# A change to a kernel

A Trainium2 kernel in raw Bass. Each change is traced through the code before it is run; then its result is given, and at the end why.

## The inputs

From the reference program:

~~~python
kernel_name = 'mk_adj_preln_d4_adj_r2_6800c9'
~~~

The reference program's inputs, by name, type and shape:

~~~text
x: float32 [64, 128, 128]
adj: float32 [64, 128, 128]
nodemask: float32 [64, 128]
L0_gnn_weight: float32 [5, 128, 128]
L0_gnn_w_ih: float32 [384, 128]
L0_gnn_w_hh: float32 [384, 128]
L0_gnn_b_ih: float32 [384]
L0_gnn_b_hh: float32 [384]
L1_gnn_theta: float32 [128, 128]
L1_gnn_W_h: float32 [128, 128]
L1_gnn_W_t: float32 [128, 128]
L1_gnn_b_t: float32 [128]
L2_gnn_W1: float32 [5, 128, 256]
L2_gnn_b1: float32 [5, 256]
L2_gnn_W2: float32 [5, 256, 128]
L2_gnn_b2: float32 [5, 128]
L2_gnn_fusion_w: float32 [5]
L3_gnn_W: float32 [128, 128]
L3_gnn_b: float32 [128]
~~~

## The kernel

This version passes the check below. Parts that the changes do not touch are left out, as marked.

~~~python
import concourse.bass as bass
from concourse import mybir
from contextlib import ExitStack
LN_EPS = 1e-5
QUAD = 4
QUADS = 4
LAYERS = 5
GROUP_RUNS = [[(0, 25)], [(0, 9)], [(0, 1), (9, 15)], [(6, 9), (12, 15)], [(3, 6), (9, 12)]]
GROUP_GRAPHS = [4, 8, 16, 16, 16]
ZONE = 25
def graph_stack(nc, x, adj, nodemask, conv_w, w_ih, w_hh, b_ih, b_hh, theta, W_h, W_t, b_t,
                W1, b1, W2, b2, fusion_w, W3, b3, out):
    f32, f32r = mybir.dt.float32, mybir.dt.float32r
    ALU, ACT, AX = mybir.AluOpType, mybir.ActivationFunctionType, mybir.AxisListType
    B, N, D = x.shape
    RG = QUAD * QUADS
    HALF = RG // 2
    ROUNDS = B // RG
    STEPS = LAYERS * QUADS
    PRODUCED = STEPS + QUADS
    E = W1.shape[2]
    EH = E // 128
    NG = len(GROUP_RUNS)
    SIZE = [sum(b - a for a, b in runs) for runs in GROUP_RUNS]
    TILES = [(g, t * G, G, G * SIZE[g]) for g, G in enumerate(GROUP_GRAPHS) for t in range(RG // G)]
    TILES.sort(key=lambda tile: tile[1] + tile[2])
    NT = len(TILES)
    ctx = ExitStack()
    with ctx:
        ctx.enter_context(nc.allow_non_contiguous_dma("small transposed loads at the start"))
        def sb(name, shape, dt=f32):
            return ctx.enter_context(nc.sbuf_tensor(name, shape, dt))
        ident = sb("ident", [128, 128])
        neg_half, neg_one, eps_ln, eps_deg = (sb(n, [128, RG]) for n in ("neg_half", "neg_one", "eps_ln", "eps_deg"))
        top_ones = sb("top_ones", [128, 128])
        gmask = [sb(f"gmask{g}", [128, GROUP_GRAPHS[g]]) for g in range(NG)]
        mask_nat = sb("mask_nat", [B, 128])
        w3T = sb("w3T", [128, 128])
        mask_all = sb("mask_all", [128, B])
        whh_hi, whh_lo = sb("whh_hi", [128, 3, 128], f32r), sb("whh_lo", [128, 3, 128], f32r)
        wc_hi, wc_lo = sb("wc_hi", [128, LAYERS, 384], f32r), sb("wc_lo", [128, LAYERS, 384], f32r)
        bih, bhh, brz = sb("bih", [128, 3]), sb("bhh", [128, 3]), sb("brz", [128, 2])
        brz2 = sb("brz2", [128, 2])
        wl1 = sb("wl1", [128, 384])
        bt_bc, b3_bc = sb("bt_bc", [128, 128]), sb("b3_bc", [128, 128])
        w1_sb, w2_sb = sb("w1_sb", [128, NG, E]), sb("w2_sb", [128, NG, EH, 128])
        b1_sb, b2_sb = sb("b1_sb", [128, NG, EH]), sb("b2_sb", [128, NG])
        fw, fmax, fexp, fsum, finv, fshare = (sb(n, [128, NG if n in ("fw", "fexp", "fshare") else 1])
                                              for n in ("fw", "fmax", "fexp", "fsum", "finv", "fshare"))
        x_in = sb("x_in", [128, RG, 128])
        adj_in = sb("adj_in", [128, RG, 128])
        x_res = sb("x_res", [128, RG, 128])
        edge = sb("edge", [128, RG, 128])
        adjT = sb("adjT", [128, RG, 128])
        adjTI = sb("adjTI", [128, RG, 128])
# ... lines 56 to 67 left out
        hT = sb("hT", [128, RG, 128])
# ... lines 69 to 82 left out
        blocks0, blocks = sb("blocks0", [128, NT, 128]), sb("blocks", [128, NT, 128])
        normT = sb("normT", [128, NT, 128])
        packed = sb("packed", [128, NT, 128])
        sup1 = sb("sup1", [128, 2, E])
        hid = sb("hid", [128, 2, EH, 128])
        sup2 = sb("sup2", [128, 2, 128])
        conv2 = sb("conv2", [128, 2, 128])
        fused = sb("fused", [128, ZONE, RG])
        y = [hT[:, q * QUAD:(q + 1) * QUAD, :] for q in range(QUADS)]
        scaled = [packed[:, 4 * i:4 * i + QUAD, :] for i in range(2)]
        bank = [ctx.enter_context(nc.psum_tensor(f"bank{i}", [128, 512], f32)) for i in range(2)]
        quad_bank = ctx.enter_context(nc.psum_tensor("quad_bank", [128, 4, 512], f32))
        bank += [quad_bank[:, i, :] for i in range(4)]
        bank += [ctx.enter_context(nc.psum_tensor(f"bank{i}", [128, 512], f32)) for i in (6, 7)]
        T_BANK, G_BANK, R_BANK, Z_BANK, H_BANK, I_BANK, A_BANK, B_BANK = bank
        sem = {n: ctx.enter_context(nc.semaphore(n)) for n in (
            "weights_loaded", "late_weights_loaded", "x_loaded", "adj_loaded", "rows_loaded", "stored",
            "x_res_loaded", "adj_in_free", "rows_free", "pe_passed", "dve_passed",
            "cleared", "consts", "dve_setup", "dve_turns", "w_turned", "w_turned_read", "wc_made", "wc_hi_made", "setup_done", "fexp_done",
            "mask_round", "degs", "degs_eps", "norm1_ready", "dis_ready", "norms", "adj_turned", "adjT_ready", "adjTI_made",
            "adjT_scaled", "adjTI_scaled", "edge_ready",
            "group_sum", "group_safe", "group_pow", "blocks_half", "blocks_ready",
            "blocks_turned", "normT_ready",
            "h_new", "h_hi_new", "h_lo_new", "h_turned", "hn_ready", "g_made", "g_hi_ready",
            "g_lo_ready", "gates_r", "gates_h", "hb_ready", "gates_n", "gates_z", "r_ready", "z_ready",
            "rh_ready", "pre_ready", "n_ready", "hd_ready", "zd_ready",
# ... lines 109 to 115 left out
        for L in range(4):
            for n in ("stats", "mv", "var", "pow", "rstd", "xn", "turned", "h"):
                sem[f"ln{L}_{n}"] = ctx.enter_context(nc.semaphore(f"ln{L}_{n}"))
        def cols(q):
            return slice(q * QUAD, (q + 1) * QUAD)
        def per_graph(t, q):
            return t[:, cols(q)].unsqueeze(2).to_broadcast([128, QUAD, 128])
        def per_quad(t):
            return t[:].unsqueeze(1).to_broadcast([128, QUAD, 128])
        def quad(t):
            return t.rearrange("p (b d) -> p b d", b=QUAD)
        def turns(stages, units=QUADS):
            def turn_of(turn):
                for n in reversed(range(len(stages))):
                    if 0 <= turn - n < units and stages[n]:
                        stages[n](turn - n)
            return [lambda turn=turn: turn_of(turn) for turn in range(units + len(stages) - 1)]
        def pipelined(stages, units=QUADS):
            for turn in turns(stages, units):
                turn()
        def middle_layers(second_layer, turn_zone, grouped):
            begun = {ENDS: (), ENDS + 1: (0,), ENDS + 2: (1,), ENDS + 3: range(2, len(grouped))}
            for t in range(3, ENDS + QUADS):
                second_layer[t]()
                if t >= ENDS:
                    if turn_zone:
                        turn_zone(t - ENDS)
                    for u in begun[t]:
                        grouped[u]()
        def both(first, second):
            def work():
                first()
                second()
            return work
        def pause(engine, passed):
            engine.sem_inc(sem[passed], 1)
        def snap(engine, value):
            return value if isinstance(value, int) else engine.snap(value)
        def every_round(engine, work):
            work(0, False, True)
            with engine.Fori(1, ROUNDS - 1) as r:
                work(r, True, True)
            work(ROUNDS - 1, True, False)
# ... lines 159 to 163 left out
        LAST_LAYER_STEPS = 15
        ENDS = 7
        N_EARLY, N_LATE = 8, 13
# ... lines 167 to 170 left out
        def _(sp):
            def load_adjacency(r):
                for b in range(0, RG, HALF):
                    sp.dma_start(adj_in[:, b:b + HALF], adj[bass.ds(r * RG + b, HALF)].rearrange("b n m -> n b m")
                                 ).then_inc(sem["adj_loaded"], 16)
            def load_rows(r):
                for g, t, ra, ca in row_loads:
                    G, runs = GROUP_GRAPHS[g], GROUP_RUNS[g]
                    n0 = sum(b - a for a, b in runs[:ra])
                    m0 = sum(b - a for a, b in runs[:ca])
                    (na, nb), (ma, mb) = runs[ra], runs[ca]
                    sp.dma_start(rows[g][n0 * G:(n0 + nb - na) * G, t, m0:m0 + mb - ma],
                                 adj[bass.ds(r * RG + t * G, G), na:nb, ma:mb].rearrange("b n m -> n b m")
                                 ).then_inc(sem["rows_loaded"], 16)
            def load_x(r):
                for b in range(0, RG, HALF):
                    sp.dma_start(x_in[:, b:b + HALF], x[bass.ds(r * RG + b, HALF)].rearrange("b n d -> n b d")
                                 ).then_inc(sem["x_loaded"], 16)
            load_x(0)
            w = sem["weights_loaded"]
# ... lines 191 to 200 left out
            w = sem["late_weights_loaded"]
# ... lines 202 to 210 left out
            def store_round(done):
                for q in range(QUADS):
                    sp.wait_ge(sem["out_ready"], done * QUADS + (q + 1 - QUADS))
                    sp.dma_start(out[bass.ds(done * RG + (q * QUAD - RG), QUAD)].rearrange("b n d -> n b d"),
                                 x_res[:, cols(q), :]).then_inc(sem["stored"], 16)
# ... lines 216 to 223 left out
                sp.wait_ge(sem["stored"], r * (16 * QUADS) + 16)
# ... lines 225 to 232 left out
            sp.wait_ge(sem["stored"], 16 + 16 * QUADS * ROUNDS)
        @block.tensor
        def _(pe):
            def turn_adjacency(r, q):
                dst = (A_BANK, B_BANK)[q % 2]
                pe.wait_ge(sem["adj_loaded"], r * 32 + 32)
                if q >= 2:
                    pe.wait_ge(sem["adjT_ready"], r * QUADS + q - 1)
                for j in range(QUAD):
                    last = nc.tensor.transpose(dst[:, j * 128:(j + 1) * 128], adj_in[:, q * QUAD + j, :], ident[:])
                last.then_inc(sem["adj_turned"], 1)
                if q == QUADS - 1:
                    pe.wait_ge(sem["adj_turned"], r * QUADS + QUADS)
                    pe.sem_inc(sem["adj_in_free"], 1)
            def turn_first_norm(r, q, after_adjacency=True):
                pe.wait_ge(sem["ln0_xn"], r * QUADS + q + 1)
                if q >= 2:
                    pe.wait_ge(sem["h_new"], r * PRODUCED + q - 1)
                elif after_adjacency:
                    pe.wait_ge(sem["adjT_ready"], r * QUADS + (QUADS - 1 + q))
                for j in range(QUAD):
                    last = nc.tensor.transpose((A_BANK, B_BANK)[q % 2][:, j * 128:(j + 1) * 128],
                                               xn0[:, q * QUAD + j, :], ident[:])
                last.then_inc(sem["ln0_turned"], 1)
            def turn_blocks(r, before):
                if before:
                    pe.wait_ge(sem["l3_scaled"], r * QUADS)
                pe.wait_ge(sem["adjT_ready"], r * QUADS + QUADS)
                pe.wait_ge(sem["blocks_ready"], r + 1)
                for k, (g, b0, G, n) in enumerate(TILES):
                    half, at = BLOCK_AT[k]
                    last = nc.tensor.transpose((A_BANK, B_BANK)[half][0:n, at:at + n], blocks[0:n, k, 0:n], ident[0:n, 0:n])
                last.then_inc(sem["blocks_turned"], 1)
            def turn_h(new, s):
                pe.wait_ge(sem["h_new"], new)
                for j in range(QUAD):
                    last = nc.tensor.transpose(T_BANK[:, j * 128:(j + 1) * 128], h[s][:, j * 128:(j + 1) * 128], ident[:])
                last.then_inc(sem["h_turned"], 1)
            def aggregate(step, s):
                pe.wait_ge(sem["hn_ready"], step + 1)
                for j in range(QUAD):
                    last = nc.tensor.matmul(G_BANK[:, j * 128:(j + 1) * 128], hn[s % 2][:, j, :],
                                            edge[:, s * QUAD + j, :], start=True, stop=True)
                last.then_inc(sem["g_made"], 1)
            def split_matmul(dst, w_hi, w_lo, m_hi, m_lo, start, stop):
                nc.tensor.matmul(dst[:], w_hi, m_hi, start=start, stop=False)
                nc.tensor.matmul(dst[:], w_lo, m_hi, start=False, stop=False)
                return nc.tensor.matmul(dst[:], w_hi, m_lo, start=False, stop=stop)
            def step_of(steps, new, n, following=True, middle=None):
# ... lines 282 to 296 left out
                ch, cl = wc_hi[:, layer, :], wc_lo[:, layer, :]
                split_matmul(R_BANK, ch[:, 0:128], cl[:, 0:128], g_hi[k][:], g_lo[k][:], False, True).then_inc(sem["gates_r"], 1)
                pe.wait_ge(sem["pre_ready"], steps + n + 1)
                split_matmul(I_BANK, ch[:, 256:384], cl[:, 256:384], g_hi[k][:], g_lo[k][:], True, True).then_inc(sem["gates_n"], 1)
                split_matmul(Z_BANK, ch[:, 128:256], cl[:, 128:256], g_hi[k][:], g_lo[k][:], False, True).then_inc(sem["gates_z"], 1)
            pe.wait_ge(sem["consts"], 1)
            pe.wait_ge(sem["weights_loaded"], 16 * N_EARLY)
            for i in range(3):
                nc.tensor.transpose(bank[2][:, i * 128:(i + 1) * 128], wih_nat[:, i, :], ident[:])
# ... lines 306 to 310 left out
            nc.tensor.transpose(bank[5][:, 128:256], w3_nat[:], ident[:])
            nc.tensor.transpose(bank[5][:, 256:256 + B], mask_nat[:], ident[0:B, 0:B]).then_inc(sem["w_turned"], 1)
            for q in range(QUADS):
                turn_first_norm(0, q, False)
# ... lines 315 to 321 left out
            def last_layer(done):
                middle, after = [None] * STEPS, [None] * STEPS
                def number(q):
                    return done * QUADS + (q + 1 - QUADS)
                def back(q):
                    if q == 0:
                        pe.wait_ge(sem["l2_added"], done * NT)
                    if q >= 2:
                        pe.wait_ge(sem["l2_out"], number(q - 2))
                    for j in range(QUAD):
                        last = nc.tensor.transpose((A_BANK, B_BANK)[q % 2][0:ZONE, j * 128:(j + 1) * 128], fused[:, :, q * QUAD + j], ident[:])
                    last.then_inc(sem["l2_back"], 1)
                def turn(q):
                    pe.wait_ge(sem["ln3_xn"], number(q))
                    if q:
                        pe.wait_ge(sem["ln3_h"], number(q - 1))
                    else:
                        pe.wait_ge(sem["l2_out"], number(QUADS - 1))
                    for j in range(QUAD):
                        last = nc.tensor.transpose(B_BANK[:, j * 128:(j + 1) * 128], xn[:, q * QUAD + j, :], ident[:])
                    last.then_inc(sem["ln3_turned"], 1)
                def linear(q):
                    pe.wait_ge(sem["ln3_h"], number(q))
                    if q:
                        pe.wait_ge(sem["l3_y"], number(q - 1))
                    for j in range(QUAD):
                        nc.tensor.matmul(A_BANK[:, j * 128:(j + 1) * 128], hT[:, q * QUAD + j, :], w3T[:],
                                         start=True, stop=False)
                        last = nc.tensor.matmul(A_BANK[:, j * 128:(j + 1) * 128], top_ones[:], b3_bc[:],
                                                start=False, stop=True)
                    last.then_inc(sem["l3_lin"], 1)
                def aggregate_last(q):
                    if q == 0:
                        pe.wait_ge(sem["adjTI_scaled"], number(QUADS - 1))
                        pe.wait_ge(sem["ln3_h"], number(QUADS - 1))
                    if q == 1:
                        pe.wait_ge(sem["l3_y"], number(QUADS - 1))
                    if q >= 2:
                        pe.wait_ge(sem["l3_scaled"], number(q - 2))
                    pe.wait_ge(sem["l3_y"], number(q))
                    for j in range(QUAD):
                        last = nc.tensor.matmul((B_BANK, A_BANK)[q % 2][:, j * 128:(j + 1) * 128], adjTI[:, q * QUAD + j, :], y[q][:, j, :],
                                                start=True, stop=True)
                    last.then_inc(sem["l3_agg"], 1)
# ... lines 366 to 372 left out
            def round_of_products(r, before, following):
                quads = snap(pe, r * QUADS)
                def turn_norm(L, q, dst):
                    pe.wait_ge(sem[f"ln{L}_xn"], quads + q + 1)
                    if q:
                        pe.wait_ge(sem[f"ln{L}_h"], quads + q)
                    for j in range(QUAD):
                        last = nc.tensor.transpose(dst[:, j * 128:(j + 1) * 128], xn[:, q * QUAD + j, :], ident[:])
                    last.then_inc(sem[f"ln{L}_turned"], 1)
                def turn_out(q):
                    pe.wait_ge(sem["h_new"], r * PRODUCED + STEPS + q + 1)
                    if q >= 2:
                        pe.wait_ge(sem["l1_x"], quads + q - 1)
                    elif q == 0:
                        pe.wait_ge(sem["normT_ready"], r + 1)
                    for j in range(QUAD):
                        last = nc.tensor.transpose((A_BANK, B_BANK)[q % 2][:, j * 128:(j + 1) * 128],
                                                   h[q][:, j * 128:(j + 1) * 128], ident[:])
                    last.then_inc(sem["l1_turned"], 1)
                def l1_linear(q):
                    if q == 0:
                        pe.wait_ge(sem["late_weights_loaded"], 16 * N_LATE)
                    pe.wait_ge(sem["ln1_h"], quads + q + 1)
                    if q == 0:
                        pe.wait_ge(sem["r_ready"], r * STEPS + STEPS + 1)
                    else:
                        pe.wait_ge(sem["l1_f_hom"], quads + q)
                    for j in range(QUAD):
                        last = nc.tensor.matmul(R_BANK[:, j * 128:(j + 1) * 128], hT[:, q * QUAD + j, :], wl1[:, 0:128],
                                                start=True, stop=True)
                    last.then_inc(sem["l1_hom_lin"], 1)
                    if q == 0:
                        pe.wait_ge(sem["z_ready"], r * STEPS + STEPS + 1)
                    else:
                        pe.wait_ge(sem["l1_gate"], quads + q)
                    for j in range(QUAD):
                        nc.tensor.matmul(Z_BANK[:, j * 128:(j + 1) * 128], hT[:, q * QUAD + j, :], wl1[:, 256:384],
                                         start=True, stop=False)
                        last = nc.tensor.matmul(Z_BANK[:, j * 128:(j + 1) * 128], top_ones[:], bt_bc[:],
                                                start=False, stop=True)
                    last.then_inc(sem["l1_gate_lin"], 1)
                    if q < 2:
                        pe.wait_ge(sem["hb_ready" if q == 0 else "pre_ready"], r * STEPS + STEPS + 1)
                    else:
                        pe.wait_ge(sem["l1_mix"], quads + q - 1)
                    for j in range(QUAD):
                        last = nc.tensor.matmul((H_BANK, I_BANK)[q % 2][:, j * 128:(j + 1) * 128], hT[:, q * QUAD + j, :],
                                                wl1[:, 128:256], start=True, stop=True)
                    last.then_inc(sem["l1_het_lin"], 1)
                def l1_aggregate(q):
                    if q == 0:
                        pe.wait_ge(sem["adjT_scaled"], quads + QUADS)
                    else:
                        pe.wait_ge(sem["l1_diff"], quads + q)
                    pe.wait_ge(sem["l1_f_hom"], quads + q + 1)
                    for j in range(QUAD):
                        last = nc.tensor.matmul(G_BANK[:, j * 128:(j + 1) * 128], adjT[:, q * QUAD + j, :],
                                                f_hom[:, q % 2, j * 128:(j + 1) * 128], start=True, stop=True)
                    last.then_inc(sem["l1_agg"], 1)
# ... lines 432 to 450 left out
                def turn_zone(q):
                    pe.wait_ge(sem["ln2_xn"], quads + q + 1)
                    pause(pe, "pe_passed")
                    for j in range(QUAD):
                        b = q * QUAD + j
                        last = nc.tensor.transpose(T_BANK[:, b * ZONE:(b + 1) * ZONE], xn[0:ZONE, b, :],
                                                   ident[0:ZONE, 0:ZONE])
                    last.then_inc(sem["zone_turned"], 1)
                tiles = snap(pe, r * NT)
                def l2_support(k):
                    g, b0, G, n = TILES[k]
                    pe.wait_ge(sem["packed_ready"], tiles + k + 1)
                    nc.tensor.matmul(R_BANK[0:n, 0:E], packed[:, k, 0:n], w1_sb[:, g, :],
                                     start=True, stop=True).then_inc(sem["l2_sup1"], 1)
                def l2_hidden(k):
                    g, b0, G, n = TILES[k]
                    pe.wait_ge(sem["l2_sup1_read"], tiles + k + 1)
                    for e in range(EH):
                        last = nc.tensor.matmul(Z_BANK[:, e * 128:e * 128 + n], sup1[0:n, k % 2, e * 128:(e + 1) * 128],
                                                normT[0:n, k, 0:n], start=True, stop=True)
                    last.then_inc(sem["l2_hid"], 1)
                def l2_support2(k):
                    g, b0, G, n = TILES[k]
                    pe.wait_ge(sem["l2_hid_read"], tiles + k + 1)
                    for e in range(EH):
                        last = nc.tensor.matmul(H_BANK[0:n, 0:128], hid[:, k % 2, e, 0:n], w2_sb[:, g, e, :],
                                                start=(e == 0), stop=(e == EH - 1))
                    last.then_inc(sem["l2_sup2"], 1)
                def l2_conv2(k):
                    g, b0, G, n = TILES[k]
                    pe.wait_ge(sem["l2_sup2_read"], tiles + k + 1)
                    if k:
                        pe.wait_ge(sem["l2_conv2_read"], tiles + k)
                    nc.tensor.matmul(I_BANK[:, 0:n], sup2[0:n, k % 2, :], normT[0:n, k, 0:n],
                                     start=True, stop=True).then_inc(sem["l2_conv2"], 1)
# ... lines 486 to 490 left out
                    def begin_aggregate():
                        pe.wait_ge(sem["edge_ready"], quads + (QUADS + 1))
                        aggregate(r * STEPS + STEPS, 0)
# ... lines 494 to 503 left out
        def _(act):
            def norm_relu(L, r, q, src, dst, parts=128, graphs=range(QUAD)):
                i = 0 if L == 0 else 1
                if graphs[0] == 0:
                    act.wait_ge(sem[f"ln{L}_rstd"], r * QUADS + q + 1)
                for j in graphs:
                    b = q * QUAD + j
                    last = nc.scalar.activation(dst[0:parts, j, :], src[0:parts, b, :], ACT.Relu,
                                                bias=shift[i][0:parts, b:b + 1], scale=rstd[i][0:parts, b:b + 1])
                if graphs[-1] == QUAD - 1:
                    last.then_inc(sem[f"ln{L}_xn"], 1)
            def first_h(r, q):
                act.wait_ge(sem["ln0_turned"], r * QUADS + q + 1)
                nc.scalar.activation(h[q][:], (A_BANK, B_BANK)[q % 2][:], ACT.Copy).then_inc(sem["h_new"], 1)
            def read_adjacency(r, q):
                act.wait_ge(sem["adj_turned"], r * QUADS + q + 1)
                nc.scalar.activation(adjT[:, cols(q), :], quad((A_BANK, B_BANK)[q % 2][:, :]), ACT.Copy
                                     ).then_inc(sem["adjT_ready"], 1)
            def read_blocks(r, tiles):
                if tiles[0] == 0:
                    act.wait_ge(sem["blocks_turned"], r + 1)
                for k in tiles:
                    n, (half, at) = TILES[k][3], BLOCK_AT[k]
                    last = nc.scalar.activation(normT[0:n, k, 0:n], (A_BANK, B_BANK)[half][0:n, at:at + n],
                                                ACT.Copy, scale=dinv[0:n, k:k + 1])
                if tiles[-1] == NT - 1:
                    last.then_inc(sem["normT_ready"], 1)
            def turned_h(step, s):
                act.wait_ge(sem["h_turned"], step + 1)
                nc.scalar.activation(hn[s % 2][:], quad(T_BANK[:, :]), ACT.Copy).then_inc(sem["hn_ready"], 1)
            def aggregate_hi(step, s):
                act.wait_ge(sem["g_made"], step + 1)
                nc.scalar.activation(g_hi[s % 2][:], G_BANK[:], ACT.Copy).then_inc(sem["g_hi_ready"], 1)
# ... lines 537 to 565 left out
                def normalise(q, graphs):
                    norm_relu(3, done - 1, q, x_res, xn[:, cols(q), :], graphs=graphs)
                def read_norm(q):
                    act.wait_ge(sem["ln3_turned"], done * QUADS + (q + 1 - QUADS))
                    nc.scalar.activation(hT[:, cols(q), :], quad(B_BANK[:, :]), ACT.Copy).then_inc(sem["ln3_h"], 1)
                def read_linear(q):
                    act.wait_ge(sem["l3_lin"], done * QUADS + (q + 1 - QUADS))
                    nc.scalar.activation(y[q], quad(A_BANK[:, :]), ACT.Copy).then_inc(sem["l3_y"], 1)
# ... lines 574 to 580 left out
            def round_of_activations(r, before, following):
                quads = snap(act, r * QUADS)
                def turned_norm(L, q):
                    act.wait_ge(sem[f"ln{L}_turned"], quads + q + 1)
                    nc.scalar.activation(hT[:, cols(q), :], quad(T_BANK[:, :]), ACT.Copy).then_inc(sem[f"ln{L}_h"], 1)
                def l1_read_linear(q):
                    k = q % 2
                    act.wait_ge(sem["l1_hom_lin"], quads + q + 1)
                    if q >= 2:
                        act.wait_ge(sem["l1_mix"], quads + q - 1)
                    nc.scalar.activation(f_hom[:, k, :], R_BANK[:], ACT.Copy).then_inc(sem["l1_f_hom"], 1)
                    act.wait_ge(sem["l1_gate_lin"], quads + q + 1)
                    nc.scalar.activation(gate_th[k][:], Z_BANK[:], ACT.Tanh, scale=0.5).then_inc(sem["l1_gate"], 1)
                def l1_exp(q):
                    k = q % 2
                    act.wait_ge(sem["l1_mix"], quads + q + 1)
                    nc.scalar.activation(neg[k][:], mix[k][:], ACT.Relu, scale=-1.0).then_inc(sem["l1_neg"], 1)
                    act.wait_ge(sem["l1_neg"], quads + q + 1)
                    if q >= 2:
                        act.wait_ge(sem["l1_elu"], quads + q - 1)
                    nc.scalar.activation(ex[k][:], quad(neg[k][:, :]), ACT.Exp, scale=-1.0).then_inc(sem["l1_exp"], 1)
# ... lines 602 to 614 left out
                        def norm_graph(q=b // QUAD, j=b % QUAD):
                            norm_relu(0, r + 1, q, x_in, xn0[:, cols(q), :], graphs=[j])
# ... lines 617 to 639 left out
                def read_support(k):
                    n = TILES[k][3]
                    act.wait_ge(sem["l2_sup1"], tiles + k + 1)
                    nc.scalar.activation(sup1[0:n, k % 2, :], R_BANK[0:n, 0:E], ACT.Copy).then_inc(sem["l2_sup1_read"], 1)
                def read_hidden(k):
                    g, b0, G, n = TILES[k]
                    act.wait_ge(sem["l2_hid"], tiles + k + 1)
                    for e in range(EH):
                        last = nc.scalar.activation(hid[:, k % 2, e, 0:n], Z_BANK[:, e * 128:e * 128 + n], ACT.Relu,
                                                    bias=b1_sb[:, g, e:e + 1])
                    last.then_inc(sem["l2_hid_read"], 1)
                act.wait_ge(sem["late_weights_loaded"], 16 * N_LATE)
                grouped = turns([read_support, read_hidden, None, None], NT)
                if following:
# ... lines 654 to 662 left out
                for piece in early[k] + late[k]:
                    piece()
        @block.gpsimd
        def _(pool):
            nc.gpsimd.memset(neg_half[:], -0.5)
            nc.gpsimd.memset(neg_one[:], -1.0)
            nc.gpsimd.memset(eps_ln[:], LN_EPS)
            nc.gpsimd.memset(eps_deg[:], 1e-6)
            nc.gpsimd.memset(deg2[:], 1.0)
            nc.gpsimd.memset(top_ones[:], 1.0)
            nc.gpsimd.memset(ident[:], 0.0).then_inc(sem["cleared"], 1)
            pool.wait_ge(sem["cleared"], 1)
            nc.gpsimd.affine_select(out=top_ones[:], in_=top_ones[:], compare_op=ALU.is_equal, fill=0.0, base=0,
                                    pattern=[[0, 128]], channel_multiplier=1)
            nc.gpsimd.affine_select(out=ident[:], in_=ident[:], compare_op=ALU.not_equal, fill=1.0, base=0,
                                    pattern=[[-1, 128]], channel_multiplier=1).then_inc(sem["consts"], 1)
            pool.wait_ge(sem["consts"], 1)
            pool.sem_inc(sem["stored"], 16)
            for n in ("hb_ready", "r_ready", "z_ready", "pre_ready"):
                pool.sem_inc(sem[n], 1)
            def power(L, r, q):
                c, i = cols(q), 0 if L == 0 else 1
                pool.wait_ge(sem[f"ln{L}_mv"], r * QUADS + q + 1)
                nc.gpsimd.tensor_tensor(var_eps[i][:, c], mv[i][:, c, 1], eps_ln[:, c], ALU.add)
                nc.gpsimd.tensor_tensor(neg_mean[i][:, c], mv[i][:, c, 0], neg_one[:, c], ALU.mult).then_inc(sem[f"ln{L}_var"], 1)
                pool.wait_ge(sem[f"ln{L}_var"], r * QUADS + q + 1)
                nc.gpsimd.tensor_tensor(rstd[i][:, c], var_eps[i][:, c], neg_half[:, c], ALU.pow).then_inc(sem[f"ln{L}_pow"], 1)
                pool.wait_ge(sem[f"ln{L}_pow"], r * QUADS + q + 1)
                nc.gpsimd.tensor_tensor(shift[i][:, c], neg_mean[i][:, c], rstd[i][:, c], ALU.mult).then_inc(sem[f"ln{L}_rstd"], 1)
            def group_power(r):
                pool.wait_ge(sem["group_safe"], r + 1)
                nc.gpsimd.tensor_tensor(deg_pow[:], deg_safe[:], neg_half[:, 0:NT], ALU.pow).then_inc(sem["group_pow"], 1)
            def low_half(new, s):
                pool.wait_ge(sem["h_hi_new"], new + 1)
                nc.gpsimd.tensor_tensor(h_lo[s][:], h[s][:], h_hi[s][:].bitcast(f32), ALU.subtract).then_inc(sem["h_lo_new"], 1)
            for q in range(QUADS):
                power(0, 0, q)
            for q in range(QUADS):
                low_half(q, q)
            def round_of_small_work(r, before, following):
                quads = snap(pool, r * QUADS)
                def mask_of_round():
                    nc.gpsimd.tensor_copy(mask_r[:], mask_all[:, bass.ds(r * RG, RG)]).then_inc(sem["mask_round"], 1)
                def add_identity(q):
                    pool.wait_ge(sem["adjT_ready"], quads + q + 1)
                    nc.gpsimd.tensor_tensor(adjTI[:, cols(q), :], adjT[:, cols(q), :],
                                            per_quad(ident), ALU.add).then_inc(sem["adjTI_made"], 1)
                def second_layer_degrees():
                    pool.wait_ge(sem["degs"], r * QUADS + QUADS)
                    nc.gpsimd.tensor_tensor(degs1[:], deg1[:], eps_deg[:], ALU.add)
                    nc.gpsimd.tensor_scalar(degs3[:], deg3[:], 1.0, 1e-8, ALU.add, ALU.add).then_inc(sem["degs_eps"], 1)
                    pool.wait_ge(sem["degs_eps"], r + 1)
                    nc.gpsimd.tensor_tensor(norm1[:], degs1[:], neg_half[:], ALU.pow).then_inc(sem["norm1_ready"], 1)
                def last_layer_degrees():
                    nc.gpsimd.tensor_tensor(dis[:], degs3[:], neg_half[:], ALU.pow).then_inc(sem["dis_ready"], 1)
                    pool.wait_ge(sem["dis_ready"], r + 1)
                    nc.gpsimd.tensor_tensor(dis_mask[:], dis[:], mask_r[:], ALU.mult).then_inc(sem["norms"], 1)
                def scale_adjT(q):
                    pool.wait_ge(sem["norm1_ready"], r + 1)
                    nc.gpsimd.tensor_tensor(adjT[:, cols(q), :], adjT[:, cols(q), :], per_graph(norm1, q),
                                            ALU.mult).then_inc(sem["adjT_scaled"], 1)
                def scale_adjTI(q):
                    pool.wait_ge(sem["adjTI_made"], quads + q + 1)
                    nc.gpsimd.tensor_tensor(adjTI[:, cols(q), :], adjTI[:, cols(q), :], per_graph(dis, q),
                                            ALU.mult).then_inc(sem["adjTI_scaled"], 1)
                def clear_fused():
                    nc.gpsimd.memset(fused[:], 0.0).then_inc(sem["fused_zero"], 1)
                second_layer = turns([lambda q: power(1, r, q), None, None, None, None, None,
                                      lambda q: power(2, r, q)])
# ... lines 732 to 764 left out
        def _(dve):
            def graph_stats(L, q, src, parts=128):
                i = 0 if L == 0 else 1
                for j in range(QUAD):
                    last = nc.vector.bn_stats(stats[i][0:parts, q * QUAD + j, :], src[0:parts, q * QUAD + j, :])
                last.then_inc(sem[f"ln{L}_stats"], 1)
            def mean_variance(L, r, q, parts=128):
                i = 0 if L == 0 else 1
                dve.wait_ge(sem[f"ln{L}_stats"], r * QUADS + q + 1)
                pause(dve, "dve_passed")
                for j in range(QUAD):
                    last = nc.vector.bn_aggr(mv[i][0:parts, q * QUAD + j, :], stats[i][0:parts, q * QUAD + j, :])
                last.then_inc(sem[f"ln{L}_mv"], 1)
            def norm_stats(L, r, q, src, parts=128):
                graph_stats(L, q, src, parts)
                mean_variance(L, r, q, parts)
            def edges(r, q):
                if q == 0:
                    dve.wait_ge(sem["adj_loaded"], r * 32 + 32)
                nc.vector.tensor_scalar(edge[:, cols(q), :], adj_in[:, cols(q), :], 0.0, None,
                                        ALU.not_equal).then_inc(sem["edge_ready"], 1)
            def degrees_abs(q):
                nc.vector.tensor_reduce(out=deg1[:, cols(q)], in_=adj_in[:, cols(q), :], op=ALU.add, axis=AX.X,
                                        apply_absolute_value=True)
            def degrees(r, q):
                nc.vector.tensor_reduce(out=deg3[:, cols(q)], in_=adj_in[:, cols(q), :], op=ALU.add, axis=AX.X
                                        ).then_inc(sem["degs"], 1)
                if q == QUADS - 1:
                    dve.wait_ge(sem["degs"], r * QUADS + QUADS)
                    dve.sem_inc(sem["adj_in_free"], 1)
            def group_degrees(r):
                dve.wait_ge(sem["rows_loaded"], (r + 1) * (16 * len(row_loads)))
                for k, (g, b0, G, n) in enumerate(TILES):
                    last = nc.vector.reduce_sum(deg2[0:n, k:k + 1], rows[g][0:n, b0 // G, :], axis=AX.X)
                last.then_inc(sem["group_sum"], 1)
                dve.wait_ge(sem["group_sum"], 3 * r + 1)
                nc.vector.tensor_scalar(deg_zero[:], deg2[:], -1.0, None, ALU.is_equal)
                nc.vector.tensor_scalar(deg_some[:], deg2[:], -1.0, None, ALU.not_equal).then_inc(sem["group_sum"], 1)
                dve.wait_ge(sem["group_sum"], 3 * r + 2)
                nc.vector.scalar_tensor_tensor(deg_safe[:], deg2[:], 1.0, deg_zero[:], ALU.add, ALU.add).then_inc(sem["group_safe"], 1)
            def group_norms(r):
                dve.wait_ge(sem["group_pow"], r + 1)
                nc.vector.tensor_tensor(dinv[:], deg_pow[:], deg_some[:], ALU.mult).then_inc(sem["group_sum"], 1)
                dve.wait_ge(sem["group_sum"], 3 * r + 3)
            def group_blocks(r, half):
                for k, (g, b0, G, n) in list(enumerate(TILES))[(NT // 2) * half:NT // 2 if half == 0 else NT]:
                    m = SIZE[g]
                    last = nc.vector.scalar_tensor_tensor(
                        blocks0[0:n, k, 0:n].rearrange("p (m b) -> p m b", b=G),
                        rows[g][0:n, b0 // G, :].unsqueeze(2).to_broadcast([n, m, G]), dinv[0:n, k:k + 1],
                        gmask[g][0:n, :].unsqueeze(1).to_broadcast([n, m, G]), ALU.mult, ALU.mult)
                last.then_inc(sem["blocks_half"], 1)
            def group_identity(r, half):
                dve.wait_ge(sem["blocks_half"], 2 * r + 1 + half)
                if half:
                    dve.sem_inc(sem["rows_free"], 1)
                for k, (g, b0, G, n) in list(enumerate(TILES))[(NT // 2) * half:NT // 2 if half == 0 else NT]:
                    last = nc.vector.scalar_tensor_tensor(blocks[0:n, k, 0:n], ident[0:n, 0:n], dinv[0:n, k:k + 1],
                                                          blocks0[0:n, k, 0:n], ALU.mult, ALU.add)
                if half:
                    last.then_inc(sem["blocks_ready"], 1)
            def split_h(new, s):
                dve.wait_ge(sem["h_new"], new + 1)
                nc.vector.tensor_copy(h_hi[s][:], h[s][:]).then_inc(sem["h_hi_new"], 1)
            def aggregate_lo(step, s):
                dve.wait_ge(sem["g_hi_ready"], step + 1)
                nc.vector.tensor_tensor(g_lo[s % 2][:], G_BANK[:], g_hi[s % 2][:].bitcast(f32),
                                        ALU.subtract).then_inc(sem["g_lo_ready"], 1)
            def step_of(steps, new, n, following=True, beside=()):
                s, k = n % QUADS, n % 2
                if following:
# ... lines 836 to 846 left out
                dve.wait_ge(sem["n_ready"], steps + n + 1)
                nc.vector.tensor_tensor(hd[k][:], h[s][:], gn[k][:], ALU.subtract).then_inc(sem["hd_ready"], 1)
                dve.wait_ge(sem["hd_ready"], steps + n + 1)
                dve.wait_ge(sem["z_ready"], steps + n + 2)
                nc.vector.scalar_tensor_tensor(zd[k][:], gz[k][:], 1.0, hd[k][:], ALU.add, ALU.mult).then_inc(sem["zd_ready"], 1)
                dve.wait_ge(sem["zd_ready"], steps + n + 1)
                nc.vector.scalar_tensor_tensor(h[s][:], zd[k][:], 0.5, gn[k][:], ALU.mult, ALU.add).then_inc(sem["h_new"], 1)
                if n < STEPS - QUADS:
                    split_h(new + QUADS + n, s)
            dve.wait_ge(sem["x_loaded"], 32)
            for q in range(QUADS):
                norm_stats(0, 0, q, x_in)
            dve.wait_ge(sem["weights_loaded"], 16 * N_EARLY)
            dve.wait_ge(sem["consts"], 1)
            nc.vector.tensor_tensor(brz2[:], bih[:, 0:2], bhh[:, 0:2], ALU.add).then_inc(sem["dve_turns"], 1)
            for g, G in enumerate(GROUP_GRAPHS):
                n = G * SIZE[g]
# ... lines 864 to 875 left out
            nc.vector.tensor_tensor(whh_lo[:], bank[3][:, 0:384].rearrange("e (g c) -> e g c", g=3),
                                    whh_hi[:].bitcast(f32), ALU.subtract).then_inc(sem["w_turned_read"], 1)
            nc.vector.tensor_reduce(out=fmax[:], in_=fw[:], op=ALU.max, axis=AX.X, negate=True).then_inc(sem["dve_setup"], 1)
            for q in range(QUADS):
                split_h(q, q)
# ... lines 881 to 895 left out
                def grouped_residual(q):
                    dve.wait_ge(sem["l2_back"], done * QUADS + (q + 1 - QUADS))
                    nc.vector.tensor_tensor(x_res[0:ZONE, cols(q), :], quad((A_BANK, B_BANK)[q % 2][:, :])[0:ZONE],
                                            x_res[0:ZONE, cols(q), :], ALU.add).then_inc(sem["l2_out"], 1)
                def stats_of(q):
                    dve.wait_ge(sem["l2_out"], done * QUADS + (q + 1 - QUADS))
                    graph_stats(3, q, x_res)
                def scale(q):
                    dve.wait_ge(sem["l3_agg"], done * QUADS + (q + 1 - QUADS))
                    if q == 0:
                        dve.wait_ge(sem["norms"], done)
                    nc.vector.tensor_tensor(scaled[q % 2], quad((B_BANK, A_BANK)[q % 2][:, :]), per_graph(dis_mask, q),
                                            ALU.mult).then_inc(sem["l3_scaled"], 1)
                def finish(q):
                    dve.wait_ge(sem["l3_scaled"], done * QUADS + (q + 1 - QUADS))
                    nc.vector.scalar_tensor_tensor(x_res[:, cols(q), :], scaled[q % 2], 0.0, x_res[:, cols(q), :],
                                                   ALU.max, ALU.add).then_inc(sem["out_ready"], 1)
# ... lines 913 to 919 left out
            def round_of_elementwise(r, before, following):
                quads = snap(dve, r * QUADS)
                def next_stats(q):
                    if q == 0:
                        dve.wait_ge(sem["x_loaded"], r * 32 + 64)
                    graph_stats(0, q, x_in)
                def l1_residual(q):
# ... lines 927 to 938 left out
                def l1_gate(q):
# ... lines 940 to 948 left out
                    dve.wait_ge(sem["l1_het_lin"], quads + q + 1)
                    nc.vector.tensor_tensor(diff[k][:], agg_n[k][:], het[:], ALU.subtract).then_inc(sem["l1_diff"], 1)
                    dve.wait_ge(sem["l1_diff"], quads + q + 1)
                    nc.vector.scalar_tensor_tensor(gated[k][:], gate_th[k][:], 1.0, diff[k][:], ALU.add, ALU.mult
# ... lines 953 to 958 left out
                def l1_finish(q):
                    k = q % 2
                    dve.wait_ge(sem["l1_exp"], quads + q + 1)
                    nc.vector.scalar_tensor_tensor(gated[k][:], mix[k][:], 0.0, ex[k][:, :, :].rearrange("p b d -> p (b d)"),
                                                   ALU.max, ALU.add).then_inc(sem["l1_elu"], 1)
                    dve.wait_ge(sem["l1_elu"], quads + q + 1)
                    nc.vector.scalar_tensor_tensor(x_res[:, cols(q), :], quad(gated[k][:, :]), -1.0, x_res[:, cols(q), :],
                                                   ALU.add, ALU.add).then_inc(sem["l1_out"], 1)
                    dve.wait_ge(sem["l1_out"], quads + q + 1)
                    norm_stats(2, r, q, x_res, ZONE)
                second_layer = turns([l1_residual, None, None, None, l1_gate, None, l1_finish, None])
                gap, after = last_layer(r) if before else ([()] * STEPS, [()] * STEPS)
                for q in range(QUADS):
                    if not before:
                        gap[q], after[q] = (lambda q=q: degrees_abs(q),), (lambda q=q: degrees(r, q),)
                    if following:
                        gap[5 + q] += (lambda q=q: next_stats(q),)
                        after[5 + q] += (lambda q=q: mean_variance(0, r + 1, q),)
                after[6] += (lambda: group_degrees(r),)
                after[8] += (lambda: group_norms(r),)
                for half in range(2):
                    gap[9 + half] += (lambda half=half: group_blocks(r, half),)
                    after[9 + half] += (lambda half=half: group_identity(r, half),)
                for k in range(3):
                    after[17 + k] += (second_layer[k],)
                aggregate_lo(r * STEPS, 0)
                for k in range(STEPS):
                    step_of(r * STEPS, r * PRODUCED, k, k + 1 < STEPS, gap[k])
# ... lines 987 to 989 left out
                def read_support2(k):
                    n = TILES[k][3]
                    dve.wait_ge(sem["l2_sup2"], tiles + k + 1)
                    nc.vector.tensor_copy(sup2[0:n, k % 2, :], H_BANK[0:n, 0:128]).then_inc(sem["l2_sup2_read"], 1)
                def add_group(k):
                    g, b0, G, n = TILES[k]
                    dve.wait_ge(sem["l2_conv2"], tiles + k + 1)
                    nc.vector.tensor_scalar(conv2[:, k % 2, 0:n], I_BANK[:, 0:n], b2_sb[:, g:g + 1], 0.0,
                                            ALU.add, ALU.max).then_inc(sem["l2_conv2_read"], 1)
                    dve.wait_ge(sem["l2_conv2_read"], tiles + k + 1)
                    if k:
# ... lines 1001 to 1010 left out
                    last.then_inc(sem["l2_added"], 1)
                dve.wait_ge(sem["late_weights_loaded"], 16 * N_LATE)
                grouped = turns([None, None, read_support2, add_group], NT)
                if following:
# ... lines 1015 to 1025 left out
_INS = ['x', 'adj', 'nodemask', 'L0_gnn_weight', 'L0_gnn_w_ih', 'L0_gnn_w_hh', 'L0_gnn_b_ih', 'L0_gnn_b_hh',
        'L1_gnn_theta', 'L1_gnn_W_h', 'L1_gnn_W_t', 'L1_gnn_b_t', 'L2_gnn_W1', 'L2_gnn_b1', 'L2_gnn_W2',
        'L2_gnn_b2', 'L2_gnn_fusion_w', 'L3_gnn_W', 'L3_gnn_b']
def kernel(**inputs):
# ... lines 1030 to 1034 left out
    for name in _INS:
        a = np.ascontiguousarray(inputs[name])
        arrays[f"in_{name}"] = a
        args.append(nc.dram_tensor(f"in_{name}", a.shape, mybir.dt.from_np(a.dtype), kind="ExternalInput").ap())
    shape = tuple(inputs["x"].shape)
    args.append(nc.dram_tensor("out_x", shape, mybir.dt.float32, kind="ExternalOutput").ap())
# ... lines 1041 to 1044 left out
~~~

## The check

Each version is built for the chip and then run in the instruction-level simulator with its race detector on. The run must end, and the outputs must be finite and agree with the reference within bounds. A version can fail by a data race, a semaphore race, a deadlock, NaN or inf, wrong values, a read of memory that it has not written, or a refusal by the build. The simulator fills memory that was never written with NaN and refuses most reads of bytes that still belong to an earlier tile.

## Change 1, to the kernel above

~~~diff
--- before.py
+++ after.py
@@ -32,7 +32,6 @@
             return ctx.enter_context(nc.sbuf_tensor(name, shape, dt))
         ident = sb("ident", [128, 128])
         neg_half, neg_one, eps_ln, eps_deg = (sb(n, [128, RG]) for n in ("neg_half", "neg_one", "eps_ln", "eps_deg"))
-        top_ones = sb("top_ones", [128, 128])
         gmask = [sb(f"gmask{g}", [128, GROUP_GRAPHS[g]]) for g in range(NG)]
         mask_nat = sb("mask_nat", [B, 128])
         w3T = sb("w3T", [128, 128])
@@ -43,6 +42,8 @@
         brz2 = sb("brz2", [128, 2])
         wl1 = sb("wl1", [128, 384])
         bt_bc, b3_bc = sb("bt_bc", [128, 128]), sb("b3_bc", [128, 128])
+        bias_rows = sb("bias_rows", [128, 2, 128], f32r)
+        ones_r = sb("ones_r", [128, 128], f32r)
         w1_sb, w2_sb = sb("w1_sb", [128, NG, E]), sb("w2_sb", [128, NG, EH, 128])
         b1_sb, b2_sb = sb("b1_sb", [128, NG, EH]), sb("b2_sb", [128, NG])
         fw, fmax, fexp, fsum, finv, fshare = (sb(n, [128, NG if n in ("fw", "fexp", "fshare") else 1])
@@ -89,6 +90,7 @@
         conv2 = sb("conv2", [128, 2, 128])
         fused = sb("fused", [128, ZONE, RG])
         y = [hT[:, q * QUAD:(q + 1) * QUAD, :] for q in range(QUADS)]
+        bias_hi, bias_low = packed[:, 0:2, :], packed[:, 2:4, :]
         scaled = [packed[:, 4 * i:4 * i + QUAD, :] for i in range(2)]
         bank = [ctx.enter_context(nc.psum_tensor(f"bank{i}", [128, 512], f32)) for i in range(2)]
         quad_bank = ctx.enter_context(nc.psum_tensor("quad_bank", [128, 4, 512], f32))
@@ -96,7 +98,7 @@
         bank += [ctx.enter_context(nc.psum_tensor(f"bank{i}", [128, 512], f32)) for i in (6, 7)]
         T_BANK, G_BANK, R_BANK, Z_BANK, H_BANK, I_BANK, A_BANK, B_BANK = bank
         sem = {n: ctx.enter_context(nc.semaphore(n)) for n in (
-            "weights_loaded", "late_weights_loaded", "x_loaded", "adj_loaded", "rows_loaded", "stored",
+            "weights_loaded", "late_weights_loaded", "bias_rows_made", "x_loaded", "adj_loaded", "rows_loaded", "stored",
             "x_res_loaded", "adj_in_free", "rows_free", "pe_passed", "dve_passed",
             "cleared", "consts", "dve_setup", "dve_turns", "w_turned", "w_turned_read", "wc_made", "wc_hi_made", "setup_done", "fexp_done",
             "mask_round", "degs", "degs_eps", "norm1_ready", "dis_ready", "norms", "adj_turned", "adjT_ready", "adjTI_made",
@@ -122,6 +124,8 @@
             return t[:, cols(q)].unsqueeze(2).to_broadcast([128, QUAD, 128])
         def per_quad(t):
             return t[:].unsqueeze(1).to_broadcast([128, QUAD, 128])
+        def bias_row(i):
+            return bias_rows[:, i, :].unsqueeze(1).to_broadcast([128, QUAD, 128])
         def quad(t):
             return t.rearrange("p (b d) -> p b d", b=QUAD)
         def turns(stages, units=QUADS):
@@ -344,11 +348,10 @@
                     pe.wait_ge(sem["ln3_h"], number(q))
                     if q:
                         pe.wait_ge(sem["l3_y"], number(q - 1))
-                    for j in range(QUAD):
-                        nc.tensor.matmul(A_BANK[:, j * 128:(j + 1) * 128], hT[:, q * QUAD + j, :], w3T[:],
-                                         start=True, stop=False)
-                        last = nc.tensor.matmul(A_BANK[:, j * 128:(j + 1) * 128], top_ones[:], b3_bc[:],
-                                                start=False, stop=True)
+                    nc.tensor.matmul(A_BANK[:], ones_r[:], bias_row(1), start=True, stop=False)
+                    for j in range(QUAD):
+                        last = nc.tensor.matmul(A_BANK[:, j * 128:(j + 1) * 128], hT[:, q * QUAD + j, :], w3T[:],
+                                                start=False, stop=j == QUAD - 1)
                     last.then_inc(sem["l3_lin"], 1)
                 def aggregate_last(q):
                     if q == 0:
@@ -392,6 +395,7 @@
                 def l1_linear(q):
                     if q == 0:
                         pe.wait_ge(sem["late_weights_loaded"], 16 * N_LATE)
+                        pe.wait_ge(sem["bias_rows_made"], 3)
                     pe.wait_ge(sem["ln1_h"], quads + q + 1)
                     if q == 0:
                         pe.wait_ge(sem["r_ready"], r * STEPS + STEPS + 1)
@@ -405,11 +409,10 @@
                         pe.wait_ge(sem["z_ready"], r * STEPS + STEPS + 1)
                     else:
                         pe.wait_ge(sem["l1_gate"], quads + q)
-                    for j in range(QUAD):
-                        nc.tensor.matmul(Z_BANK[:, j * 128:(j + 1) * 128], hT[:, q * QUAD + j, :], wl1[:, 256:384],
-                                         start=True, stop=False)
-                        last = nc.tensor.matmul(Z_BANK[:, j * 128:(j + 1) * 128], top_ones[:], bt_bc[:],
-                                                start=False, stop=True)
+                    nc.tensor.matmul(Z_BANK[:], ones_r[:], bias_row(0), start=True, stop=False)
+                    for j in range(QUAD):
+                        last = nc.tensor.matmul(Z_BANK[:, j * 128:(j + 1) * 128], hT[:, q * QUAD + j, :], wl1[:, 256:384],
+                                                start=False, stop=j == QUAD - 1)
                     last.then_inc(sem["l1_gate_lin"], 1)
                     if q < 2:
                         pe.wait_ge(sem["hb_ready" if q == 0 else "pre_ready"], r * STEPS + STEPS + 1)
@@ -669,11 +672,8 @@
             nc.gpsimd.memset(eps_ln[:], LN_EPS)
             nc.gpsimd.memset(eps_deg[:], 1e-6)
             nc.gpsimd.memset(deg2[:], 1.0)
-            nc.gpsimd.memset(top_ones[:], 1.0)
             nc.gpsimd.memset(ident[:], 0.0).then_inc(sem["cleared"], 1)
             pool.wait_ge(sem["cleared"], 1)
-            nc.gpsimd.affine_select(out=top_ones[:], in_=top_ones[:], compare_op=ALU.is_equal, fill=0.0, base=0,
-                                    pattern=[[0, 128]], channel_multiplier=1)
             nc.gpsimd.affine_select(out=ident[:], in_=ident[:], compare_op=ALU.not_equal, fill=1.0, base=0,
                                     pattern=[[-1, 128]], channel_multiplier=1).then_inc(sem["consts"], 1)
             pool.wait_ge(sem["consts"], 1)
@@ -823,6 +823,22 @@
                                                           blocks0[0:n, k, 0:n], ALU.mult, ALU.add)
                 if half:
                     last.then_inc(sem["blocks_ready"], 1)
+            def make_bias_rows():
+                dve.wait_ge(sem["late_weights_loaded"], 16 * N_LATE)
+                nc.vector.tensor_scalar(ones_r[:], ident[:], 0.0, 1.0, ALU.mult, ALU.add)
+                nc.vector.tensor_copy(bias_hi[:, 0].bitcast(f32r), bt_bc[:])
+                nc.vector.tensor_copy(bias_hi[:, 1].bitcast(f32r), b3_bc[:]).then_inc(sem["bias_rows_made"], 1)
+                dve.wait_ge(sem["bias_rows_made"], 1)
+                for i, b in enumerate((bt_bc, b3_bc)):
+                    last = nc.vector.tensor_tensor(bias_low[:, i], b[:], bias_hi[:, i], ALU.subtract)
+                last.then_inc(sem["bias_rows_made"], 1)
+                dve.wait_ge(sem["bias_rows_made"], 2)
+                for i in range(2):
+                    nc.vector.tensor_scalar(bias_low[:, i], bias_low[:, i], ident[:, 1:2], None, ALU.mult)
+                    pause(dve, "dve_passed")
+                    last = nc.vector.scalar_tensor_tensor(
+                        bias_rows[:, i], bias_hi[:, i], ident[:, 0:1], bias_low[:, i], ALU.mult, ALU.add)
+                last.then_inc(sem["bias_rows_made"], 1)
             def split_h(new, s):
                 dve.wait_ge(sem["h_new"], new + 1)
                 nc.vector.tensor_copy(h_hi[s][:], h[s][:]).then_inc(sem["h_hi_new"], 1)
@@ -974,6 +990,8 @@
                     if following:
                         gap[5 + q] += (lambda q=q: next_stats(q),)
                         after[5 + q] += (lambda q=q: mean_variance(0, r + 1, q),)
+                if not before:
+                    after[12] += (make_bias_rows,)
                 after[6] += (lambda: group_degrees(r),)
                 after[8] += (lambda: group_norms(r),)
                 for half in range(2):
~~~

### Trace

1. The hunks in order:
 - `top_ones` goes.
 - `bias_rows` [128,2,128] and `ones_r` [128,128], both f32r, arrive.
 - `bias_hi` and `bias_low` alias `packed` slots 0-1 and 2-3.
 - Semaphore `bias_rows_made` arrives.
 - `bias_row(i)` broadcasts one row block four times along the free dimension.
 - `linear` (A_BANK) and `l1_linear` (Z_BANK) now open the bank with one 512-column bias matmul, then run four accumulating matmuls.
 - `l1_linear` at q == 0 waits for `bias_rows_made` >= 3.
 - The pool memset and select of `top_ones` go.
 - DVE gains `make_bias_rows`, placed in `after[12]` when `not before`.

2. Removed names. Both printed matmuls that used `top_ones` are replaced. The `cleared` increment sits on the `ident` memset and `consts` on the `ident` select, and both remain. No wait lost its increment.

3. Is the arithmetic right? `ones_r` is `ident * 0.0 + 1.0`, one everywhere. `bias_hi` is the bias rounded to f32r, and `bias_low` the remainder. Column 0 of `ident` is one on partition 0 only, column 1 on partition 1 only. So `bias_rows[:, i]` holds hi on partition 0, low on partition 1 and zero on the rest. With a stationary operand of ones, each output row receives hi + low, which is the bias. The loads of `bt_bc` and `b3_bc` are left out; the removed product multiplied all 128 partitions of each, so they held finite values there. The values agree.

4. Does the bank accumulate correctly? For q = 0, `nc.tensor.matmul(Z_BANK[:], ones_r[:], bias_row(0), start=True, stop=False)` covers 512 fp32 columns, one 2 KiB bank. The Trainium skill's page on PSUM says a first matmul clears the written-bits over the bank and overwrites, and that later matmuls without the flag add where the bit is set. All 512 columns are set, so j = 0, 1, 2 and 3 with `start=False` add onto columns 0-127, 128-255, 256-383 and 384-511. The old order opened the group anew for each j; the new one opens it once. `stop` falls at j = 3, and the reader waits for the increment on that same matmul. A_BANK behaves likewise. The waits for `l1_gate`, `z_ready` and `l3_y` still stand before the opening matmul, so an earlier reader is not overtaken.

5. Operand legality. `ones_r` and `bias_rows` are both f32r and written by DVE as f32r, as `whh_hi` is. The moving operand has 4 x 128 elements with a zero step in a free dimension; partitions stay in dimension 0. The two-dimensional destination has the same 512 elements. DVE operands all lie in SBUF and start at partition 0.

6. Does the scratch in `packed` collide with other users? `if not before` holds only for `work(0, False, True)`, so the scratch is used once, at step 12 of round 0. `scaled` is used by `last_layer`, which runs only with `before`. The body of `pack_zone` is left out; its tiles come from the zone, after `ln2_xn`, hence after `l1_out`, and that chain begins with `l1_linear`, which waits for count 3. A write of `packed` there follows the scratch.

7. Counts and hang. `bias_rows_made` is raised by one after the two copies, by one after the two subtractions, and by one after the last `scalar_tensor_tensor`: 1, 2, 3. DVE waits for 1 and 2, PE for 3, and in later rounds the value stays at 3. One engine increments, with its own waits between, so no wait can be met by a different increment. The DVE wait for `late_weights_loaded` is for the same 16 * N_LATE that `l1_linear` needs soon afterwards. No cycle shows; the issuing lines for late loads are left out.

8. Dependences inside `make_bias_rows`.
 - Copies to subtractions: `dve.wait_ge(sem["bias_rows_made"], 1)` stands between.
 - Subtractions to the loop: the wait for 2 stands between.
 - Loop, i = 0: `nc.vector.tensor_scalar(bias_low[:, i], bias_low[:, i], ident[:, 1:2], None, ALU.mult)` writes `packed` slot 2, 512 bytes on 128 partitions, without any `then_inc`. Next is `pause(dve, "dve_passed")`, then `scalar_tensor_tensor` reads `bias_low[:, 0]`, the same slot 2.
 - Loop, i = 1: the same pair on slot 3.
 Question: does `pause` order the pair?

9. `pause` is `engine.sem_inc(sem[passed], 1)`. It increments `dve_passed` and waits for nothing; no wait on `dve_passed` is printed here. The Trainium skill's page on PSUM says sequencer-only semaphore operations wait only for earlier instructions to be dispatched, not completed. Its page on VectorE says the pipeline drain does not make a same-engine read-after-write safe, and that a semaphore, one intervening DVE operation or strict ordering is needed. A sequencer increment is none of these.

10. Could the kernel's other code show that a pause suffices? `mean_variance` has `dve.wait_ge(sem[f"ln{L}_stats"], ...)` before its `pause`; the wait is the ordering there. `turn_zone` also waits on `ln2_xn` first. `degrees` waits for its own completion before a `sem_inc`, which would be needless if the increment implied completion. Elsewhere DVE pairs such as `hd`, then `zd`, then `h` carry an increment and a wait. So the two pairs in the new loop are the only printed dependent ones guarded by a bare pause.

11. Neighbours and space. After the loop, the next DVE work is step 13, which touches other buffers. SBUF grows by 1024 + 512 - 512 = 1024 bytes per partition; with declarations left out no total can be formed.

12. Weighing. The arithmetic, bank opening, scratch lifetime and counts all hold. The unordered read of `bias_low[:, i]` after its in-place scaling occurs at step 12 of the first round on every schedule, and the race detector should meet it before any output is compared. Were the stale value read, the result would also carry the low part wrongly on partition 0, a small effect. The expected failure is a data race on `packed` slot 2.

Verdict before the run: it fails with a data race (chance of passing: 15 in 100).

### Result

The version failed with a data race.

~~~text
RaceCondition: Single-core race (core 0)
READ(packed) without proper synchronization with prior op WRITE(packed) which is DVE instruction #232, but this READ is only synchronized with DVE instructions through #231.
Prior Instruction I-6405 : DVE TensorScalarPtr wait:S[bias_rows_made]>=2 out=[dt.float32@packed_set+256:[[1152, 128], [1, 128]]] in=[dt.float32@packed_set+256:[[1152, 128], [1, 128]], dt.float32@ident_set+1:[[128, 128], [1, 1]]] op0=AluOpType.mult reverse0=False op1=AluOpType.bypass reverse1=False apply_transpose=False is_tensor_scalar_addr=False is_scalar_tensor_tensor=False is_tensor_tensor_scan=False negate_second_output=False 
Current Instruction I-6407 : DVE TensorScalarPtr out=[dt.float32r@bias_rows_set:[[256, 128], [1, 128]]] in=[dt.float32@packed_set:[[1152, 128], [1, 128]], dt.float32@ident_set:[[128, 128], [1, 1]], dt.float32@packed_set+256:[[1152, 128], [1, 128]]] op0=AluOpType.mult reverse0=False op1=AluOpType.add reverse1=False apply_transpose=False is_tensor_scalar_addr=False is_scalar_tensor_tensor=True is_tensor_tensor_scan=False negate_second_output=False 
~~~

## Trying a fix

Steps 8 and 9 found this: #232 is the i = 0 scaling of packed+256 (I-6405), and I-6407 reads it, synchronized only through #231. Both scalings need a completion increment and a DVE wait before either sum; PE must then await 4, also covering i = 1.

~~~diff
--- before.py
+++ after.py
@@ -396,5 +396,5 @@
                     if q == 0:
                         pe.wait_ge(sem["late_weights_loaded"], 16 * N_LATE)
-                        pe.wait_ge(sem["bias_rows_made"], 3)
+                        pe.wait_ge(sem["bias_rows_made"], 4)
                     pe.wait_ge(sem["ln1_h"], quads + q + 1)
                     if q == 0:
@@ -835,6 +835,8 @@
                 dve.wait_ge(sem["bias_rows_made"], 2)
                 for i in range(2):
-                    nc.vector.tensor_scalar(bias_low[:, i], bias_low[:, i], ident[:, 1:2], None, ALU.mult)
-                    pause(dve, "dve_passed")
+                    last = nc.vector.tensor_scalar(bias_low[:, i], bias_low[:, i], ident[:, 1:2], None, ALU.mult)
+                last.then_inc(sem["bias_rows_made"], 1)
+                dve.wait_ge(sem["bias_rows_made"], 3)
+                for i in range(2):
                     last = nc.vector.scalar_tensor_tensor(
                         bias_rows[:, i], bias_hi[:, i], ident[:, 0:1], bias_low[:, i], ALU.mult, ALU.add)
~~~

The increment on the second scaling and the wait for 3 order both scalings before both sums; the two subtractions already used this form, and the message accepts #231 as synchronized. Counts become 1, 2, 3, 4, and PE waits for the last, so no hang is added. No buffer grows. What remains is a fault the race hid, such as a left-out user of packed or a bound on the values. Chance of passing: 88 in 100.

The patched version passed the check.

The pass bears out counts 3 and 4, and the check met no second fault behind the race; the patched version was not run on a chip. The patch cures the fault with a real completion wait. "before either sum" asks too much: of the two scaled slots the sum at i = 0 reads only slot 2, so it needs the first scaling alone. Nor does each scaling need its own increment: the patch has one, on the second, and it covers both. The shared wait also holds the sum at i = 0 behind the second scaling, and the whole change is kept. The printed code shows no other place to mend.

## Why change 1 failed

The Trainium skill's VectorE page gives the ground: the pipeline drain after a DVE operation does not make a same-engine read after a write safe; to pass the check, a DVE read of what an earlier DVE instruction wrote needs a wait or an explicit drain between them. Before the change these lines had no such pair: the biases went straight from `bt_bc` and `b3_bc` into the product with `top_ones`.

On a chip the ordering is missing too. The stale cases measured there are a per-partition scalar and a tail read of a tile; a full 128-column read from its head is neither, so actual corruption is unclear (not run).

The trace in hindsight. The forecast was right, by the real cause. Steps 8 and 9 decided it.

Step 12 is too narrow in "carry the low part wrongly on partition 0": a stale read takes the unscaled low part on every partition. Partition 1 is right either way; all the other 127 should hold zero. The product with `ones_r` sums over the partitions and would take in the unwanted low parts of partitions 2 to 127, so "a small effect" is not shown either.

Step 3 rested on left-out loads: low on partition 1 is the right remainder only if `bt_bc` and `b3_bc` hold the bias there too. Step 6 rested on the unseen code that writes `packed` for the tiles (the name `pack_zone` is not in the printed lines), step 7 on the unseen late loads. Step 6 is also too narrow in "runs only with `before`": the final wait for `16 + 16 * QUADS * ROUNDS` on `stored` needs the last round's layer as well, which no round with `before` runs; it likely comes after the rounds, long after the scratch, so the conclusion stands. The patched version keeps all three designs and passes in the simulator, which settles those doubts for the check.

To carry over. When a setup chain is added on VectorE, find for each instruction that reads an earlier one's output a completion increment on the writer, or on a later compute instruction of the same engine, and a wait for that new count, or else an explicit drain between the two; a bare `sem_inc` between them orders nothing.
